# A change to a kernel

A Trainium2 kernel in raw Bass. Each change is traced through the code before it is run; then its result is given, and at the end why.

## The kernel

This version passes the check below. Parts that the changes do not touch are left out, as marked.

~~~python
from contextlib import ExitStack
import concourse.bass as bass
from concourse import mybir
F32 = mybir.dt.float32
F32R = mybir.dt.float32r
BF16 = mybir.dt.bfloat16
ALU = mybir.AluOpType
ACT = mybir.ActivationFunctionType
AX = mybir.AxisListType
P = 128
B, T, D = 2, 1024, 256
TT = B * T // P
BT = T // P
DC = D // P
HEADS, CON, ROPE = 16, 16, 32
HD = CON + ROPE
J = 4
G = HEADS // J
KVR, QR = 64, 128
E, F = 8, 256
FC = F // P
TOKH = 128
W = 512
FULL = 256
NW = B * T // W
BIG = float(2 ** 100)
LOWEST = -3.0e38
class Chain:
    def __init__(self, eng, sem, base=0):
        self.eng, self.sem, self.base, self.n = eng, sem, base, 0
    def did(self, ins):
        self.n += 1
        ins.then_inc(self.sem, 1)
        return ins
    def settle(self):
        self.eng.wait_ge(self.sem, self.base + self.n)
def head_start(eng, *sems):
    for s in sems:
        eng.sem_inc(s, 1)
def three(pe, out, stat, mov, first=True, last=True):
    (sh, sl), (mh, ml) = stat, mov
    pe.matmul(out, sh, mh, start=first, stop=False)
    pe.matmul(out, sh, ml, start=False, stop=False)
    return pe.matmul(out, sl, mh, start=False, stop=last)
def prepare(nc, d, k):
    with ExitStack() as ctx:
        def sb(name, shape, dt=F32):
            return ctx.enter_context(nc.sbuf_tensor(name, shape, dt))
        def sem(name):
            return ctx.enter_context(nc.semaphore(name))
# ... lines 51 to 82 left out
        ps = [ctx.enter_context(nc.psum_tensor(f"pa{i}", [P, W], F32)) for i in range(8)]
# ... lines 84 to 88 left out
        xn_ready, turned, xn_turned = (sem(n) for n in ("xn_ready", "turned", "xn_turned"))
# ... lines 90 to 94 left out
        with nc.Block() as block:
            @block.sync
            def _(sp):
# ... lines 98 to 101 left out
                sp.dma_start(w2[:], d["W2"]).then_inc(tok_w_in, 16)
                sp.dma_start(b2[:], d["b2"].rearrange("(p a) -> p a", a=1).to_broadcast([P, 1])).then_inc(tok_w_in, 16)
                sp.dma_start(xin[:], d["x"].rearrange("(t p) e -> p t e", p=P)).then_inc(x_in, 16)
                sp.dma_start(wq[:], d["W_q"].rearrange("(c p) r -> p c r", p=P)).then_inc(low_w_in, 16)
                sp.dma_start(wkv[:], d["W_kv"].rearrange("(c p) r -> p c r", p=P)).then_inc(low_w_in, 16)
                sp.dma_start(gkv[:], d["g_kv"].rearrange("(a r) -> a r", a=1).to_broadcast([P, KVR])).then_inc(low_w_in, 16)
                sp.dma_start(wkr[:], d["W_krope"].rearrange("(c p) n -> p c n", p=P)).then_inc(dec_w_in, 16)
                sp.dma_start(wqx[:, :, 0:J * ROPE], d["W_qrope"].rearrange("p (g n) -> p g n", g=G)).then_inc(dec_w_in, 16)
                sp.dma_start(wqx[:, :, J * ROPE:J * HD], d["W_qdec"].rearrange("p (g n) -> p g n", g=G)).then_inc(dec_w_in, 16)
                for r in range(2):
                    rows = slice(r * KVR, (r + 1) * KVR)
                    sp.dma_start(wkx[rows, :, 0:J * CON], d["W_kdec"].rearrange("p (g n) -> p g n", g=G)).then_inc(dec_w_in, 16)
                    sp.dma_start(wkx[rows, :, J * CON:], d["W_vdec"].rearrange("p (g n) -> p g n", g=G)).then_inc(dec_w_in, 16)
                sp.dma_start(k["cos"][:], d["cos"].rearrange("(t p) r -> p t r", p=P)).then_inc(tab_in, 16)
                sp.dma_start(k["sin"][:], d["sin"].rearrange("(t p) r -> p t r", p=P)).then_inc(tab_in, 16)
                sp.wait_ge(tab_in, 32)
            @block.gpsimd
            def _(pool):
# ... lines 120 to 130 left out
                                            base=0, pattern=[[1, P]], channel_multiplier=-1))
                step.did(pool.memset(lowrow[0:KVR, :], 0.0))
                step.settle()
                pool.tensor_copy(k["ident_b"][:], k["ident"][:])
                pool.tensor_copy(k["mask_qk"][:], mask1[:])
                pool.tensor_copy(k["mask_kq"][:], mask2[:]).then_inc(const_ready, 1)
                step.did(pool.memset(k["vst"][:], 0.0))
                step.settle()
                step.did(pool.memset(k["vst"][:, :, :, :, CON:CON + 1], 1.0))
                step.settle()
            def energies(pe, n):
                pe.wait_ge(hid_ready, n + 1)
                for i in range(4):
                    t = 4 * n + i
                    last = pe.matmul(ps[2][:, t:t + 1], hid[:, n % 2, i * P:(i + 1) * P], w2[:], start=True, stop=True)
                last.then_inc(en_ps, 1)
            @block.tensor
            def _(pe):
# ... lines 149 to 161 left out
                for n in range(NW):
                    pe.wait_ge(xn_ready, 4 * n + 4)
                    for c in range(DC):
# ... lines 165 to 167 left out
                        for i in range(4):
                            last = pe.transpose(ps[4 + m % 4][:, i * P:(i + 1) * P],
                                                xn[:, 4 * n + i, c * P:(c + 1) * P], k["ident"][:])
                        last.then_inc(turned, 1)
                pe.wait_ge(low_w_in, 48)
                for n in range(NW):
# ... lines 174 to 194 left out
            def _(act):
# ... lines 196 to 201 left out
                act.wait_ge(diff_ready, 1)
                act.activation(ex[:], de[:], ACT.Exp).then_inc(exp_ready, 1)
                act.wait_ge(var_ready, 1)
                act.activation(sd[:], ve[:], ACT.Sqrt).then_inc(sd_ready, 1)
                for n in range(NW):
                    for c in range(DC):
                        m = n * DC + c
                        act.wait_ge(turned, m + 1)
                        act.activation(k["xn"][:, c, n * W:(n + 1) * W], ps[4 + m % 4][:], ACT.Copy).then_inc(xn_turned, 1)
                for n in range(NW):
# ... lines 212 to 225 left out
            def _(dve):
# ... lines 227 to 248 left out
                step.settle()
                dve.tensor_scalar(ve[:], mv[:, :, 1], 1e-5, None, ALU.add).then_inc(var_ready, 1)
                dve.wait_ge(sd_ready, 1)
                step.did(dve.reciprocal(rstd[:], sd[:]))
                step.settle()
                for t in range(TT):
                    dve.tensor_scalar(xn[:, t, :], k["h"][:, t, :], mv[:, t, 0:1], rstd[:, t:t + 1],
                                      ALU.subtract, ALU.mult).then_inc(xn_ready, 1)
                dve.wait_ge(kv_sq, 2)
                step.did(dve.tensor_reduce(kvr[:], kvsq[:], AX.X, ALU.add))
                step.settle()
                dve.tensor_scalar(kvm[:], kvr[:], 1.0 / KVR, 1e-6, ALU.mult, ALU.add).then_inc(kv_mean, 1)
                dve.wait_ge(kv_sd, 1)
                step.did(dve.reciprocal(kvr[:], kvs[:]))
# ... lines 263 to 273 left out
                for n in range(NW):
                    dve.wait_ge(kv_hi, n + 1)
                    dve.scalar_tensor_tensor(out=kvtmp(k, n), in0=kvhi[:, n % 2, :].bitcast(F32), scalar=lowrow[:, 0:1],
                                             in1=ps[4 + n][:], op0=ALU.mult, op1=ALU.add).then_inc(kv_split, 1)
def kvtmp(k, n):
    return k["kv"][:, n * W:(n + 1) * W]
def chunks():
    for t in range(BT):
        for ck in range(t // 4 + 1):
            yield t, ck, min(W, (t + 1) * P - ck * W)
def steps():
    for c in range(BT // 4):
        for kt in range(4 * c + 4):
            yield c, kt, max(0, kt - 4 * c) * P
CH = list(chunks())
ST = list(steps())
NC, NS = len(CH), len(ST)
RAWS = 4
PROBS = 4
TILES = ((0, 3), (3, 6), (6, 8), (8, 8))
def slot(tiles):
    turns, pieces, projections = {1: 0, 3: 1}, {u: (2 * u - 6, 2 * u - 5) for u in range(3, 9)}, (4, 7, 10)
    where = dict(zip(projections, range(*tiles)))
    for u in range(NS):
        if u == NS - 2:
            yield "M", 0
        yield "S", u
        if u in turns:
            yield "T", turns[u]
        for x in pieces.get(u, ()):
            yield "X", x
        if u in where:
            yield "P", where[u]
        if u:
            yield "V", u - 1
    yield "V", NS - 1
    yield "O", 0
def slots(g, last):
    for b in range(B):
        half = g * 2 + b
        final = last and b == B - 1
        for j in range(J):
            more = not (final and j == J - 1)
            tiles = (0, 0) if final else TILES[j]
            ev = [e for e in slot(tiles) if more or e[0] not in "TXM"]
            yield half * J + j, half, j, b, ev
def attention(nc, k):
    with ExitStack() as ctx:
        def sb(name, shape, dt=F32):
            return ctx.enter_context(nc.sbuf_tensor(name, shape, dt))
        def sem(name):
            return ctx.enter_context(nc.semaphore(name))
        SCALE = float(1.0 / (float(HD) ** 0.5))
# ... lines 327 to 329 left out
        kraw = sb("kraw", [P, 2, J, HD])
        qd = sb("qd", [P, 2, BT, J, 2, HD])
        khl = sb("khl", [P, 2, BT, J, 2, HD], F32R)
        prob = sb("prob", [P, PROBS, W])
        mx = sb("mx", [P, 2, BT])
        mcol = sb("mcol", [P, 2, BT, 2], F32R)
        osb = sb("osb", [P, 2 * P])
        rcp = sb("rcp", [P, BT])
        kst, qa, qb = k["kst"], k["qa"], k["qb"]
        xn, qc, kv, vst, att = (k[n] for n in ("xn", "qc", "kv", "vst", "att"))
        ident, ident_b, mask_qk, mask_kq = (k[n] for n in ("ident", "ident_b", "mask_qk", "mask_kq"))
        prep = [ctx.enter_context(nc.psum_tensor(f"prep{i}", [P, W], F32)) for i in range(2)]
        mxp = [ctx.enter_context(nc.psum_tensor(f"mxp{i}", [P, W], F32)) for i in range(2)]
        sc = [ctx.enter_context(nc.psum_tensor(f"sc{i}", [P, W], F32)) for i in range(2)]
        acc = ctx.enter_context(nc.psum_tensor("acc", [P, W], F32))
        otr = ctx.enter_context(nc.psum_tensor("otr", [P, W], F32))
        (proj_done, raw_ready, arr_ready, k_turned, q_turned, kst_ready, qa_ready, qb_ready, max_ps, max_taken,
# ... lines 347 to 351 left out
        def next_half(g, b):
            return (g, 1) if b == 0 else (g + 1, 0)
        with nc.Block() as block:
            @block.tensor
            def _(pe):
                def project(g, b, n, t, turned):
                    if t >= 2:
                        pe.wait_ge(raw_ready, n * BT + (t - 1))
                    if turned is not None:
                        pe.wait_ge(kst_ready, 1 + turned)
                        pe.wait_ge(qb_ready, 1 + turned)
                    out = prep[t % 2]
                    tok = slice((b * BT + t) * P, (b * BT + t + 1) * P)
                    cols = bass.ds(g * J * ROPE, J * ROPE)
                    for c in range(DC):
                        pe.matmul(out[:, 0:J * ROPE], xn[:, c, tok], k["wkr"][:, c, cols], start=(c == 0), stop=(c == DC - 1))
                    pe.matmul(out[:, J * ROPE:J * (ROPE + HD)], qc[:, tok], k["wqx"][:, bass.ds(g, 1), :], start=True, stop=True)
                    pe.matmul(out[:, J * (ROPE + HD):7 * J * CON], kv[:, tok].bitcast(F32), k["wkx"][:, bass.ds(g, 1), :],
                              start=True, stop=True).then_inc(proj_done, 1)
                def turn(hd, j, b, hh, projected):
                    pe.wait_ge(raw_ready, projected)
                    pe.wait_ge(kst_ready, 1 + hd * 2 + hh)
                    for i in range(4):
                        last = pe.transpose(prep[0][0:2 * HD, i * P:(i + 1) * P],
                                            khl[:, b, 4 * hh + i, j].rearrange("p a r -> p (a r)").bitcast(F32), ident[:])
                    last.then_inc(k_turned, 1)
                    pe.wait_ge(qb_ready, 1 + hd * 2 + hh)
                    for i in range(4):
                        last = pe.transpose(prep[1][0:2 * HD, i * P:(i + 1) * P],
                                            qd[:, b, 4 * hh + i, j].rearrange("p a r -> p (a r)"), ident[:])
                    last.then_inc(q_turned, 1)
                def maximum(hd, r, x):
                    t, ck, w = CH[x]
                    pe.wait_ge(kst_ready, 1 + hd * 2 + (1 + t // 4))
                    pe.wait_ge(qb_ready, 1 + hd * 2 + (1 + t // 4))
                    if x < 2:
                        pe.wait_ge((mrow_ready, mrow2_ready)[x], 1 + hd)
                    else:
                        pe.wait_ge(max_taken, 1 + hd * NC + (x - 1))
                    out = mxp[x % 2]
                    q = slice(t * P, (t + 1) * P)
                    diagonal = ck == t // 4
                    full = max(w, FULL)
                    keys = kst[0:2 * HD, r, ck * W:ck * W + full]
                    pe.matmul(out[:, 0:full], qa[0:2 * HD, r, q], keys, start=True, stop=False)
                    last = pe.matmul(out[:, 0:full], qb[0:2 * HD, r, q], keys, start=False, stop=not diagonal)
                    if diagonal:
                        last = pe.matmul(out[:, w - P:w], ident_b[:], mask_qk[:], start=False, stop=True)
                    last.then_inc(max_ps, 1)
                def turn_maxima(hd, r):
                    pe.wait_ge(mcol_ready, hd + 1)
                    for hh in range(2):
                        for i in range(4):
                            last = pe.transpose(mxp[hh][0:2, i * P:(i + 1) * P],
                                                mcol[:, r, 4 * hh + i, :].bitcast(F32), ident[:])
                        last.then_inc(m_turned, 1)
                def score(hd, r, u):
                    c, kt, lo = ST[u]
                    if kt == 0:
                        pe.wait_ge((mrow_ready, mrow2_ready)[c], 1 + hd + 1)
                    pe.wait_ge(exp_done, 1 + hd * NS + (u - 1) if u else 1 + hd * NS)
                    left = min(lo, W - FULL)
                    q = slice(c * W + left, (c + 1) * W)
                    key = slice(kt * P, (kt + 1) * P)
                    out = sc[u % 2]
                    diagonal = kt >= 4 * c
                    pe.matmul(out[:, left:W], kst[:, r, key], qa[:, r, q], start=True, stop=False)
                    last = pe.matmul(out[:, left:W], kst[0:2 * HD, r, key], qb[0:2 * HD, r, q], start=False, stop=not diagonal)
                    if diagonal:
                        last = pe.matmul(out[:, lo:lo + P], ident_b[:], mask_kq[:], start=False, stop=True)
                    last.then_inc(score_ps, 1)
                def values(hd, j, b, u):
                    c, kt, lo = ST[u]
                    pe.wait_ge(exp_done, 1 + hd * NS + (u + 1))
                    if u == 0:
                        pe.wait_ge(o_taken, 1 + hd)
                    for i in range(lo // P, 4):
                        last = pe.matmul(acc[32 * i:32 * i + 32, c * P:(c + 1) * P], vst[:, b, kt, j, :],
                                         prob[:, u % PROBS, i * P:(i + 1) * P], start=(kt == 0), stop=(kt == 4 * c + i))
                    last.then_inc(av_done, 1)
                def turn_output(hd):
                    pe.wait_ge(o_taken, 1 + hd + 1)
                    pe.wait_ge(att_ready, 1 + hd)
                    for c in range(2):
                        last = pe.transpose(otr[:, c * P:(c + 1) * P], osb[:, c * P:(c + 1) * P], ident[:])
                    last.then_inc(o_turned, 1)
                def group(g, last):
                    for hd, half, j, b, events in slots(g, last):
                        ng, nb = next_half(g, b)
                        nj, tb = (j + 1, b) if j < J - 1 else (0, nb)
                        before = 0 if last and b == B - 1 else TILES[j][0]
                        for what, i in events:
                            if what == "S":
                                score(hd, j % 2, i)
                            elif what == "V":
                                values(hd, j, b, i)
                            elif what == "T":
                                if j == J - 1 and i == 0:
                                    pe.wait_ge(arr_ready, 1 + half * BT + 2 * BT)
                                turn(hd + 1, nj, tb, i, half * BT + (BT + before))
                            elif what == "X":
                                maximum(hd + 1, nj % 2, i)
                            elif what == "M":
                                turn_maxima(hd + 1, nj % 2)
                            elif what == "P":
                                project(ng, nb, half + 1, i, hd * 2 + 4)
                            else:
                                turn_output(hd)
                head_start(pe, k_turned, q_turned, av_done, o_turned)
                for t in range(BT):
                    project(0, 0, 0, t, None)
                pe.wait_ge(arr_ready, 1 + BT)
                for hh in range(2):
                    turn(0, 0, 0, hh, BT)
                for x in range(NC):
                    maximum(0, 0, x)
                turn_maxima(0, 0)
                with pe.Fori(0, G - 1) as g:
                    group(g, False)
                group(G - 1, True)
            @block.scalar
            def _(act):
                def take_raw(n, t):
                    act.wait_ge(proj_done, n * BT + (t + 1))
                    if not (isinstance(n, int) and n * BT + t < RAWS):
                        act.wait_ge(arr_ready, 1 + n * BT + (t + 1 - RAWS))
                    act.activation(raw[:, t % RAWS, :], prep[t % 2][:, 0:7 * J * CON], ACT.Copy).then_inc(raw_ready, 1)
                def operands(hd, r, hh):
                    cols = slice(hh * W, (hh + 1) * W)
                    act.wait_ge(k_turned, 1 + hd * 2 + (hh + 1))
                    if not (isinstance(hd, int) and hd < 2):
                        act.wait_ge(av_done, 1 + hd * NS - NS)
                    act.activation(kst[0:2 * HD, r, cols], prep[0][0:2 * HD, :], ACT.Copy).then_inc(kst_ready, 1)
                    act.wait_ge(q_turned, 1 + hd * 2 + (hh + 1))
                    act.activation(qa[0:2 * HD, r, cols], prep[1][0:2 * HD, :], ACT.Copy).then_inc(qa_ready, 1)
                def max_rows(hd, r):
                    act.wait_ge(m_turned, hd * 2 + 1)
                    act.activation(qa[2 * HD:2 * HD + 2, r, 0:W], mxp[0][0:2, :], ACT.Copy).then_inc(mrow_ready, 1)
                def exponential(hd, u):
                    lo = ST[u][2]
                    act.wait_ge(score_ps, hd * NS + (u + 1))
                    if not (isinstance(hd, int) and hd * NS + u < PROBS):
                        act.wait_ge(av_done, 1 + hd * NS + (max(0, u + 1 - PROBS)))
                    act.activation(prob[:, u % PROBS, lo:W], sc[u % 2][:, lo:W], ACT.Exp, scale=SCALE).then_inc(exp_done, 1)
                def group(g, last):
                    for hd, half, j, b, events in slots(g, last):
                        for what, i in events:
                            if what == "S":
                                exponential(hd, i)
                            elif what == "T":
                                operands(hd + 1, (j + 1) % 2, i)
                            elif what == "M":
                                max_rows(hd + 1, (j + 1) % 2)
                            elif what == "P":
                                take_raw(half + 1, i)
                head_start(act, kst_ready, exp_done, mrow_ready)
                for t in range(BT):
                    take_raw(0, t)
                for hh in range(2):
                    operands(0, 0, hh)
                max_rows(0, 0)
                with act.Fori(0, G - 1) as g:
                    group(g, False)
                group(G - 1, True)
            @block.gpsimd
            def _(pool):
                def arrange(n, b):
                    PSTEP = 2 * BT
                    if not (isinstance(n, int) and n < 2):
                        pool.wait_ge(k_turned, 1 + n * (2 * J) - 2 * J)
                        pool.wait_ge(q_turned, 1 + n * (2 * J) - 2 * J)
                        pool.wait_ge(av_done, 1 + n * (NS * J) - NS * J)
                    for t in range(BT):
                        u, w = t % 2, t % RAWS
                        pool.wait_ge(raw_ready, n * BT + (t + 1))
                        rope = raw[:, w, 0:2 * J * ROPE].rearrange("p (h r) -> p h r", r=ROPE)
                        cos = k["cos"][:, t:t + 1, :].to_broadcast([P, 2 * J, ROPE])
                        pool.tensor_tensor(roc[:, u], rope, cos, ALU.mult)
# ... lines 530 to 538 left out
                        pool.tensor_copy(vst[:, b, t, :, 0:CON],
                                         raw[:, w, v0:].rearrange("p (h r) -> p h r", r=CON)).then_inc(pool_step, 1)
                        pool.wait_ge(pool_step, n * PSTEP + (2 * t + 1))
                        for r in range(2):
                            pool.tensor_tensor(qd[:, b, t, :, r, CON:HD], roc[:, u, J:2 * J], ros[:, u, J:2 * J], ALU.add)
                        pool.tensor_tensor(kraw[:, u, :, CON:HD], roc[:, u, 0:J], ros[:, u, 0:J], ALU.add)
                        pool.tensor_tensor(khl[:, b, t, :, 0, CON:HD], roc[:, u, 0:J], ros[:, u, 0:J],
                                           ALU.add).then_inc(pool_step, 1)
                        pool.wait_ge(pool_step, n * PSTEP + (2 * t + 2))
                        pool.tensor_tensor(khl[:, b, t, :, 1, :], kraw[:, u], khl[:, b, t, :, 0, :].bitcast(F32),
# ... lines 549 to 556 left out
            def _(dve):
                def low_queries(hd, r, hh):
                    cols = slice(hh * W, (hh + 1) * W)
                    dve.wait_ge(qa_ready, hd * 2 + (hh + 1))
                    dve.tensor_tensor(qb[0:2 * HD, r, cols], prep[1][0:2 * HD, :],
                                      qa[0:2 * HD, r, cols].bitcast(F32), ALU.subtract).then_inc(qb_ready, 1)
                def maximum(hd, x):
                    t, ck, w = CH[x]
                    dve.wait_ge(max_ps, hd * NC + (x + 1))
                    dve.tensor_reduce(k["pmax"][:, ck, t:t + 1], mxp[x % 2][:, 0:w], AX.X, ALU.max).then_inc(max_taken, 1)
                def maxima(hd, r):
                    dve.wait_ge(max_taken, 1 + hd * NC + NC)
                    dve.tensor_tensor(mx[:, r], k["pmax"][:, 0, :], k["pmax"][:, 1, :], ALU.max).then_inc(dve_step, 1)
                    dve.wait_ge(dve_step, hd * 2 + 1)
                    dve.tensor_scalar(mcol[:, r, :, 0], mx[:, r], -1.0, None, ALU.mult).then_inc(dve_step, 1)
                    dve.wait_ge(dve_step, hd * 2 + 2)
                    dve.scalar_tensor_tensor(out=mcol[:, r, :, 1], in0=mx[:, r], scalar=-1.0,
                                             in1=mcol[:, r, :, 0].bitcast(F32), op0=ALU.mult, op1=ALU.subtract).then_inc(mcol_ready, 1)
                def max_rows(hd, r):
                    dve.wait_ge(m_turned, hd * 2 + 2)
                    dve.tensor_copy(qa[2 * HD:2 * HD + 2, r, W:2 * W], mxp[1][0:2, :]).then_inc(mrow2_ready, 1)
                def group(g, last):
                    for hd, half, j, b, events in slots(g, last):
                        for what, i in events:
                            if what == "T":
                                low_queries(hd + 1, (j + 1) % 2, i)
                            elif what == "X":
                                maximum(hd + 1, i)
                            elif what == "M":
                                maxima(hd + 1, (j + 1) % 2)
                                max_rows(hd + 1, (j + 1) % 2)
                        dve.wait_ge(av_done, 1 + hd * NS + NS)
                        dve.wait_ge(o_turned, 1 + hd)
                        dve.tensor_copy(osb[:], acc[:, 0:2 * P]).then_inc(o_taken, 1)
                        dve.wait_ge(o_turned, 1 + hd + 1)
                        o = otr[:, 0:2 * P].rearrange("p (t r) -> p t r", t=BT)
                        dve.wait_ge(att_ready, 1 + hd)
                        dve.reciprocal(rcp[:], o[:, :, CON]).then_inc(o_step, 1)
                        dve.wait_ge(o_step, hd + 1)
                        dst = att[:, b * BT:(b + 1) * BT, bass.ds((g * J + j) * CON, CON)]
                        dve.tensor_tensor(dst, o[:, :, 0:CON],
                                          rcp[:].rearrange("p (t a) -> p t a", a=1).to_broadcast([P, BT, CON]),
                                          ALU.mult).then_inc(att_ready, 1)
                head_start(dve, qb_ready, max_taken, mrow2_ready, o_taken, att_ready)
                for hh in range(2):
                    low_queries(0, 0, hh)
                for x in range(NC):
                    maximum(0, x)
                maxima(0, 0)
                max_rows(0, 0)
# ... lines 607 to 609 left out
def experts(nc, d, k):
    with ExitStack() as ctx:
        def sb(name, shape, dt=F32):
            return ctx.enter_context(nc.sbuf_tensor(name, shape, dt))
        def sem(name):
            return ctx.enter_context(nc.semaphore(name))
        att, h, ident = k["att"], k["h"], k["ident"]
# ... lines 617 to 638 left out
        R = {n: sb("r_" + n, [P, TT, E]) for n in ("lg", "ex", "p", "eq", "cd", "f1", "f2", "p2", "wd", "cb")}
        S = {n: sb("s_" + n, [P, TT]) for n in ("mx", "sum", "r", "m1", "m2", "c", "w1", "w2", "t")}
        rank = sb("rank", [P, E])
        M = {n: sb("m_" + n, [P, E, E]) for n in ("sim", "ms", "eq", "cd", "map", "id", "t")}
        V = {n: sb("v_" + n, [P, E]) for n in ("pres", "prim", "neg", "bs", "c", "go", "stay")}
# ... lines 644 to 646 left out
        ps = [ctx.enter_context(nc.psum_tensor(f"pc{i}", [P, W], F32)) for i in range(8)]
# ... lines 648 to 655 left out
        with nc.Block() as block:
            @block.sync
            def _(sp):
                sp.dma_start(wo[:], d["W_o"].rearrange("(c p) n -> p c n", p=P)).then_inc(wo_in, 16)
                sp.dma_start(gw[:], d["gateT"].rearrange("(c p) e -> p c e", p=P)).then_inc(gw_in, 16)
                sp.dma_start(M["sim"][:].rearrange("p a b -> p (a b)"),
                             d["sim"].rearrange("a b -> (a b)").rearrange("(o n) -> o n", o=1).to_broadcast([P, E * E])).then_inc(gw_in, 16)
                with sp.Fori(0, E // 2) as e2:
                    for u in range(2):
                        e = e2 * 2 + u
                        sp.wait_ge(w_split, 1 + e2 * 2)
                        sp.dma_start(gu[:, u], d["guT"][bass.ds(e, 1)].rearrange("o (c p) f -> p (o c) f", p=P)).then_inc(ex_in[u], 16)
                        sp.dma_start(dn[:, u], d["dnT"][bass.ds(e, 1)].rearrange("o (c p) f -> p (o c) f", p=P)).then_inc(ex_in[u], 16)
                sp.wait_ge(acc_done, 1 + E * NW)
                sp.dma_start(d["out"].rearrange("(t p) e -> p t e", p=P), h[:]).then_inc(out_done, 16)
# ... lines 671 to 688 left out
            def _(pe):
# ... lines 690 to 721 left out
                pe.wait_ge(const2, 2)
                pe.matmul(ps[5][:, 0:E], ones[:], V["pres"][:], start=True, stop=True).then_inc(pres_ps, 1)
                pe.wait_ge(cb_ready, 1)
                pe.wait_ge(y_lo, NW * DC)
# ... lines 726 to 738 left out
                def down(e, u, n):
                    it = e * NW + n
                    r = n % 2
                    pe.wait_ge(hml_ready, it * FC + FC)
                    pe.wait_ge(acc_done, 1 + it)
                    for i in range(4):
                        tok = slice(i * P, (i + 1) * P)
                        for fc in range(FC):
                            last = three(pe, ps[4 + i][:, 0:D], (hmh[:, r, fc, tok], hml[:, r, fc, tok]),
                                         (dnh[:, u, fc, :], dnl[:, u, fc, :]), fc == 0, fc == FC - 1)
                        last.then_inc(dn_ps, 1)
                def pair(e2, first):
                    for u in range(2):
                        for n in range(NW):
                            e = e2 * 2 + u
                            up(e, u, n)
                            if n:
                                down(e, u, n - 1)
                            elif not (first and u == 0):
                                down(e - 1, 1 - u, NW - 1)
# ... lines 759 to 761 left out
                down(E - 1, 1, NW - 1)
            @block.scalar
            def _(act):
                def high_weights(e2, u, first):
                    act.wait_ge(ex_in[u], e2 * 32 + 32)
                    if not first:
                        act.wait_ge(dn_ps, 1 + e2 * (8 * NW) + (u - 1) * (4 * NW))
                        act.wait_ge(w_split, 1 + e2 * 2 + (u - 1))
                    act.activation(guh[:, u], gu[:, u], ACT.Copy)
                    act.activation(dnh[:, u], dn[:, u], ACT.Copy).then_inc(w_hi, 1)
                for n in range(NW):
                    for c in range(DC):
                        m = n * DC + c
# ... lines 775 to 786 left out
                act.wait_ge(lg_max, 1)
                act.activation(R["ex"][:], R["lg"][:], ACT.Exp).then_inc(ex_ready, 1)
                def pair(e2, first, more):
                    for u in range(2):
                        for n in range(NW):
# ... lines 792 to 809 left out
            def _(dve):
                step = Chain(dve, dve_step)
                def did(ins):
                    step.did(ins)
                    step.settle()
                for t in range(TT):
                    dve.wait_ge(o_ps, t + 1)
                    dve.tensor_tensor(h[:, t, :], h[:, t, :], ps[4 + t % 4][:, 0:D], ALU.add).then_inc(h_ready, 1)
                dve.wait_ge(h_ready, TT)
                for t in range(TT):
# ... lines 820 to 823 left out
                step.settle()
                dve.tensor_scalar(ve[:], mv[:, :, 1], 1e-5, None, ALU.add).then_inc(var_ready, 1)
                dve.wait_ge(sd_ready, 1)
                did(dve.reciprocal(rstd[:], sd[:]))
                dve.wait_ge(at_turned, NW * DC)
                for t in range(TT):
                    dve.tensor_scalar(xn[:, t, :], h[:, t, :], mv[:, t, 0:1], rstd[:, t:t + 1],
                                      ALU.subtract, ALU.mult).then_inc(xn_ready, 1)
                for n in range(NW):
                    for c in range(DC):
# ... lines 834 to 837 left out
                def wide(s):
                    return S[s][:].rearrange("p (t a) -> p t a", a=1).to_broadcast([P, TT, E])
                def each(v):
                    return v[:].rearrange("p (a e) -> p a e", a=1).to_broadcast([P, TT, E])
# ... lines 842 to 850 left out
                def largest(src, m, f):
                    did(dve.tensor_reduce(S[m][:], R[src][:], AX.X, ALU.max))
                    did(dve.tensor_tensor(R["eq"][:], R[src][:], wide(m), ALU.is_equal))
                    did(dve.tensor_tensor(R["cd"][:], R["eq"][:], each(iot), ALU.mult))
                    did(dve.tensor_reduce(S["c"][:], R["cd"][:], AX.X, ALU.max))
                    did(dve.tensor_tensor(R[f][:], each(iot), wide("c"), ALU.is_equal))
# ... lines 857 to 868 left out
                def over_i(v):
                    return v[:].rearrange("p (a e) -> p a e", a=1).to_broadcast([P, E, E])
                def over_j(v):
                    return v[:].rearrange("p (e a) -> p e a", a=1).to_broadcast([P, E, E])
# ... lines 873 to 891 left out
                step.settle()
                dve.tensor_reduce(R["cb"][:], prod[:], AX.X, ALU.add).then_inc(cb_ready, 1)
                dve.wait_ge(cb_ready, 1)
                head_start(dve, hm_ready, acc_done)
                def gated(it, r):
                    for fc in range(FC):
                        dve.wait_ge(sg_ready, it * FC + (fc + 1))
                        dve.tensor_tensor(hm[:, r, fc, :], sg[:, r, fc, :], ps[2 * fc + 1][:], ALU.mult).then_inc(hm_ready, 1)
                    for fc in range(FC):
                        dve.wait_ge(hmh_ready, it * FC + (fc + 1))
                        dve.tensor_tensor(hml[:, r, fc, :], hm[:, r, fc, :], hmh[:, r, fc, :].bitcast(F32), ALU.subtract).then_inc(hml_ready, 1)
                def add_down(it, e, n):
                    for i in range(4):
                        t = 4 * n + i
                        dve.wait_ge(dn_ps, it * 4 + (i + 1))
                        last = dve.scalar_tensor_tensor(out=h[:, t, :], in0=ps[4 + i][:, 0:D],
                                                        scalar=R["cb"][:, t, bass.ds(e, 1)], in1=h[:, t, :],
                                                        op0=ALU.mult, op1=ALU.add)
                    last.then_inc(acc_done, 1)
                def pair(e2, first):
                    for u in range(2):
                        for n in range(NW):
                            it = e2 * (2 * NW) + (u * NW + n)
                            gated(it, n % 2)
                            if n:
                                add_down(it - 1, e2 * 2 + u, n - 1)
                            elif not (first and u == 0):
                                add_down(it - 1, e2 * 2 + (u - 1), NW - 1)
# ... lines 920 to 923 left out
def tower(nc, d):
    with ExitStack() as ctx:
        def sb(name, shape, dt=F32):
            return ctx.enter_context(nc.sbuf_tensor(name, shape, dt))
        k = {
            "h": sb("h", [P, TT, D]),
            "cos": sb("cos", [P, BT, ROPE]), "sin": sb("sin", [P, BT, ROPE]),
            "ident": sb("ident", [P, P]), "ident_b": sb("ident_b", [P, P], BF16),
            "mask_qk": sb("mask_qk", [P, P], BF16), "mask_kq": sb("mask_kq", [P, P], BF16),
            "pmax": sb("pmax", [P, 2, BT]),
        }
        with ExitStack() as inner:
            def sbi(name, shape, dt=F32):
                return inner.enter_context(nc.sbuf_tensor(name, shape, dt))
            att = sb("att", [P, TT, D])
# ... lines 939 to 952 left out
_WEIGHTS = ['L0_tok_W1', 'L0_tok_b1', 'L0_tok_W2', 'L0_tok_b2', 'L0_attn_W_kv', 'L0_attn_g_kv', 'L0_attn_W_kdec',
            'L0_attn_W_vdec', 'L0_attn_W_q', 'L0_attn_W_qdec', 'L0_attn_W_krope', 'L0_attn_W_qrope', 'L0_attn_W_o']
def kernel(**inputs):
# ... lines 956 to 973 left out
    d = {n: nc.dram_tensor("in_" + n, a.shape, mybir.dt.from_np(a.dtype), kind="ExternalInput").ap()
         for n, a in arrays.items()}
    d["out"] = nc.dram_tensor("out_h", (B * T, D), F32, kind="ExternalOutput").ap()
# ... lines 977 to 980 left out
~~~

## The check

Each version is built for the chip and then run in the instruction-level simulator with its race detector on. The run must end, and the outputs must be finite and agree with the reference within bounds. A version can fail by a data race, a semaphore race, a deadlock, NaN or inf, wrong values, a read of memory that it has not written, or a refusal by the build. The simulator fills memory that was never written with NaN and refuses most reads of bytes that still belong to an earlier tile. The race detector takes semaphore waits and drains, with what follows from them, as order. Queue order serves between TensorE's matmuls and transposes, except in the row-tile case below; on another engine it does not order a compute instruction's write after an earlier compute instruction's read, whatever the distance. It also counts as data races, when nothing orders them, two engines on one PSUM bank and 32-partition quadrant, reads included; two matmuls from different row tiles of one tiling mode into one bank and quadrant; and two Pool instructions in which different Q7 cores both read or both write the same 16 partitions, the cores being counted from each operand's start partition. A wait on an engine's compute instruction covers its earlier compute instructions. Most reads of SBUF or PSUM bytes last written under another tensor's name are refused, padding included.

## Change 1, to the kernel above

~~~diff
--- before.py
+++ after.py
@@ -134,6 +134,10 @@
                 pool.tensor_copy(k["ident_b"][:], k["ident"][:])
                 pool.tensor_copy(k["mask_qk"][:], mask1[:])
                 pool.tensor_copy(k["mask_kq"][:], mask2[:]).then_inc(const_ready, 1)
+                step.did(pool.tensor_tensor(k["fold"][:], k["ident"][:, 0:32], k["ident"][:, 32:64], ALU.add))
+                for i in range(2, 4):
+                    step.settle()
+                    step.did(pool.tensor_tensor(k["fold"][:], k["fold"][:], k["ident"][:, 32 * i:32 * i + 32], ALU.add))
                 step.did(pool.memset(k["vst"][:], 0.0))
                 step.settle()
                 step.did(pool.memset(k["vst"][:, :, :, :, CON:CON + 1], 1.0))
@@ -289,25 +293,18 @@
 ST = list(steps())
 NC, NS = len(CH), len(ST)
 RAWS = 4
-PROBS = 4
+PROBS = 8
 TILES = ((0, 3), (3, 6), (6, 8), (8, 8))
 def slot(tiles):
-    turns, pieces, projections = {1: 0, 3: 1}, {u: (2 * u - 6, 2 * u - 5) for u in range(3, 9)}, (4, 7, 10)
-    where = dict(zip(projections, range(*tiles)))
-    for u in range(NS):
-        if u == NS - 2:
-            yield "M", 0
-        yield "S", u
-        if u in turns:
-            yield "T", turns[u]
-        for x in pieces.get(u, ()):
-            yield "X", x
-        if u in where:
-            yield "P", where[u]
-        if u:
-            yield "V", u - 1
-    yield "V", NS - 1
-    yield "O", 0
+    first, after = tiles
+    order = """S2 T0 S3 P0 S4 X0 X1 V0 T1 S5 X2 X3 S6 X4 P1 S7 X5 S8 X6 X7 S9 P2 X8 X9 S10 X10 X11
+               V1 S11 M0 V2 N0 N1 O0"""
+    for event in order.split():
+        what, i = event[0], int(event[1:])
+        if what != "P":
+            yield what, i
+        elif first + i < after:
+            yield what, first + i
 def slots(g, last):
     for b in range(B):
         half = g * 2 + b
@@ -315,7 +312,7 @@
         for j in range(J):
             more = not (final and j == J - 1)
             tiles = (0, 0) if final else TILES[j]
-            ev = [e for e in slot(tiles) if more or e[0] not in "TXM"]
+            ev = [e for e in slot(tiles) if more or e[0] not in "NTXM"]
             yield half * J + j, half, j, b, ev
 def attention(nc, k):
     with ExitStack() as ctx:
@@ -333,11 +330,11 @@
         prob = sb("prob", [P, PROBS, W])
         mx = sb("mx", [P, 2, BT])
         mcol = sb("mcol", [P, 2, BT, 2], F32R)
-        osb = sb("osb", [P, 2 * P])
+        osb = sb("osb", [P, 2, W])
         rcp = sb("rcp", [P, BT])
         kst, qa, qb = k["kst"], k["qa"], k["qb"]
         xn, qc, kv, vst, att = (k[n] for n in ("xn", "qc", "kv", "vst", "att"))
-        ident, ident_b, mask_qk, mask_kq = (k[n] for n in ("ident", "ident_b", "mask_qk", "mask_kq"))
+        ident, ident_b, mask_qk, mask_kq, fold = (k[n] for n in ("ident", "ident_b", "mask_qk", "mask_kq", "fold"))
         prep = [ctx.enter_context(nc.psum_tensor(f"prep{i}", [P, W], F32)) for i in range(2)]
         mxp = [ctx.enter_context(nc.psum_tensor(f"mxp{i}", [P, W], F32)) for i in range(2)]
         sc = [ctx.enter_context(nc.psum_tensor(f"sc{i}", [P, W], F32)) for i in range(2)]
@@ -409,7 +406,8 @@
                     c, kt, lo = ST[u]
                     if kt == 0:
                         pe.wait_ge((mrow_ready, mrow2_ready)[c], 1 + hd + 1)
-                    pe.wait_ge(exp_done, 1 + hd * NS + (u - 1) if u else 1 + hd * NS)
+                    if not (isinstance(hd, int) and hd * NS + u < 2):
+                        pe.wait_ge(exp_done, 1 + hd * NS + (u - 1))
                     left = min(lo, W - FULL)
                     q = slice(c * W + left, (c + 1) * W)
                     key = slice(kt * P, (kt + 1) * P)
@@ -420,41 +418,49 @@
                     if diagonal:
                         last = pe.matmul(out[:, lo:lo + P], ident_b[:], mask_kq[:], start=False, stop=True)
                     last.then_inc(score_ps, 1)
-                def values(hd, j, b, u):
-                    c, kt, lo = ST[u]
-                    pe.wait_ge(exp_done, 1 + hd * NS + (u + 1))
-                    if u == 0:
-                        pe.wait_ge(o_taken, 1 + hd)
-                    for i in range(lo // P, 4):
-                        last = pe.matmul(acc[32 * i:32 * i + 32, c * P:(c + 1) * P], vst[:, b, kt, j, :],
-                                         prob[:, u % PROBS, i * P:(i + 1) * P], start=(kt == 0), stop=(kt == 4 * c + i))
+                def values(hd, r, j, b, v):
+                    for i in range(4):
+                        c, kt, lo = ST[4 * v + i]
+                        if i == 0:
+                            pe.wait_ge(exp_done, 1 + hd * NS + (4 * v + 4))
+                            if v < 2:
+                                pe.wait_ge(o_taken, 1 + hd * 2 + v)
+                        last = pe.matmul(acc[32 * i:32 * i + 32, lo:W], vst[:, b, kt, j, :],
+                                         prob[:, (4 * r + 4 * v + i) % PROBS, lo:W], start=(v < 2), stop=(v != 1))
                     last.then_inc(av_done, 1)
                 def turn_output(hd):
-                    pe.wait_ge(o_taken, 1 + hd + 1)
+                    pe.wait_ge(o_taken, 1 + hd * 2 + 2)
                     pe.wait_ge(att_ready, 1 + hd)
-                    for c in range(2):
-                        last = pe.transpose(otr[:, c * P:(c + 1) * P], osb[:, c * P:(c + 1) * P], ident[:])
+                    for t in range(BT):
+                        rows = 32 * (t + 1) if t < 4 else P
+                        last = pe.matmul(otr[:, t * 32:(t + 1) * 32], osb[0:rows, t // 4, (t % 4) * P:(t % 4 + 1) * P],
+                                         fold[0:rows, :], start=True, stop=True)
                     last.then_inc(o_turned, 1)
                 def group(g, last):
                     for hd, half, j, b, events in slots(g, last):
                         ng, nb = next_half(g, b)
                         nj, tb = (j + 1, b) if j < J - 1 else (0, nb)
-                        before = 0 if last and b == B - 1 else TILES[j][0]
+                        projected = half * BT + BT + (0 if last and b == B - 1 else TILES[j][0])
+                        turned = hd * 2 + 2
                         for what, i in events:
                             if what == "S":
                                 score(hd, j % 2, i)
                             elif what == "V":
-                                values(hd, j, b, i)
+                                values(hd, j % 2, j, b, i)
+                            elif what == "N":
+                                score(hd + 1, nj % 2, i)
                             elif what == "T":
                                 if j == J - 1 and i == 0:
                                     pe.wait_ge(arr_ready, 1 + half * BT + 2 * BT)
-                                turn(hd + 1, nj, tb, i, half * BT + (BT + before))
+                                turn(hd + 1, nj, tb, i, projected)
+                                turned = turned + 1
                             elif what == "X":
                                 maximum(hd + 1, nj % 2, i)
                             elif what == "M":
                                 turn_maxima(hd + 1, nj % 2)
                             elif what == "P":
-                                project(ng, nb, half + 1, i, hd * 2 + 4)
+                                project(ng, nb, half + 1, i, turned)
+                                projected = projected + 1
                             else:
                                 turn_output(hd)
                 head_start(pe, k_turned, q_turned, av_done, o_turned)
@@ -466,6 +472,8 @@
                 for x in range(NC):
                     maximum(0, 0, x)
                 turn_maxima(0, 0)
+                for u in range(2):
+                    score(0, 0, u)
                 with pe.Fori(0, G - 1) as g:
                     group(g, False)
                 group(G - 1, True)
@@ -480,24 +488,26 @@
                     cols = slice(hh * W, (hh + 1) * W)
                     act.wait_ge(k_turned, 1 + hd * 2 + (hh + 1))
                     if not (isinstance(hd, int) and hd < 2):
-                        act.wait_ge(av_done, 1 + hd * NS - NS)
+                        act.wait_ge(av_done, 1 + hd * 3 - 3)
                     act.activation(kst[0:2 * HD, r, cols], prep[0][0:2 * HD, :], ACT.Copy).then_inc(kst_ready, 1)
                     act.wait_ge(q_turned, 1 + hd * 2 + (hh + 1))
                     act.activation(qa[0:2 * HD, r, cols], prep[1][0:2 * HD, :], ACT.Copy).then_inc(qa_ready, 1)
                 def max_rows(hd, r):
                     act.wait_ge(m_turned, hd * 2 + 1)
                     act.activation(qa[2 * HD:2 * HD + 2, r, 0:W], mxp[0][0:2, :], ACT.Copy).then_inc(mrow_ready, 1)
-                def exponential(hd, u):
+                def exponential(hd, r, u):
                     lo = ST[u][2]
                     act.wait_ge(score_ps, hd * NS + (u + 1))
-                    if not (isinstance(hd, int) and hd * NS + u < PROBS):
-                        act.wait_ge(av_done, 1 + hd * NS + (max(0, u + 1 - PROBS)))
-                    act.activation(prob[:, u % PROBS, lo:W], sc[u % 2][:, lo:W], ACT.Exp, scale=SCALE).then_inc(exp_done, 1)
+                    if u % 4 == 0 and not (isinstance(hd, int) and hd * NS + u == 0):
+                        act.wait_ge(av_done, hd * 3 + u // 4)
+                    act.activation(prob[:, (4 * r + u) % PROBS, lo:W], sc[u % 2][:, lo:W], ACT.Exp, scale=SCALE).then_inc(exp_done, 1)
                 def group(g, last):
                     for hd, half, j, b, events in slots(g, last):
                         for what, i in events:
                             if what == "S":
-                                exponential(hd, i)
+                                exponential(hd, j % 2, i)
+                            elif what == "N":
+                                exponential(hd + 1, (j + 1) % 2, i)
                             elif what == "T":
                                 operands(hd + 1, (j + 1) % 2, i)
                             elif what == "M":
@@ -510,6 +520,8 @@
                 for hh in range(2):
                     operands(0, 0, hh)
                 max_rows(0, 0)
+                for u in range(2):
+                    exponential(0, 0, u)
                 with act.Fori(0, G - 1) as g:
                     group(g, False)
                 group(G - 1, True)
@@ -520,7 +532,7 @@
                     if not (isinstance(n, int) and n < 2):
                         pool.wait_ge(k_turned, 1 + n * (2 * J) - 2 * J)
                         pool.wait_ge(q_turned, 1 + n * (2 * J) - 2 * J)
-                        pool.wait_ge(av_done, 1 + n * (NS * J) - NS * J)
+                        pool.wait_ge(av_done, 1 + n * (3 * J) - 3 * J)
                     for t in range(BT):
                         u, w = t % 2, t % RAWS
                         pool.wait_ge(raw_ready, n * BT + (t + 1))
@@ -575,29 +587,37 @@
                 def max_rows(hd, r):
                     dve.wait_ge(m_turned, hd * 2 + 2)
                     dve.tensor_copy(qa[2 * HD:2 * HD + 2, r, W:2 * W], mxp[1][0:2, :]).then_inc(mrow2_ready, 1)
+                def take_output(hd, c):
+                    dve.wait_ge(av_done, 1 + hd * 3 + (c * 2 + 1))
+                    if c == 0:
+                        dve.wait_ge(o_turned, 1 + hd)
+                    dve.tensor_copy(osb[:, c, :], acc[:]).then_inc(o_taken, 1)
+                def divide(hd, g, j, b):
+                    dve.wait_ge(o_turned, 1 + hd + 1)
+                    o = otr[:, 0:BT * 32].rearrange("p (t r) -> p t r", t=BT)
+                    dve.wait_ge(att_ready, 1 + hd)
+                    dve.reciprocal(rcp[:], o[:, :, CON]).then_inc(o_step, 1)
+                    dve.wait_ge(o_step, hd + 1)
+                    dst = att[:, b * BT:(b + 1) * BT, bass.ds((g * J + j) * CON, CON)]
+                    dve.tensor_tensor(dst, o[:, :, 0:CON],
+                                      rcp[:].rearrange("p (t a) -> p t a", a=1).to_broadcast([P, BT, CON]),
+                                      ALU.mult).then_inc(att_ready, 1)
                 def group(g, last):
                     for hd, half, j, b, events in slots(g, last):
                         for what, i in events:
-                            if what == "T":
+                            if what == "V" and i != 1:
+                                take_output(hd, i // 2)
+                            elif what == "O":
+                                divide(hd, g, j, b)
+                            elif what == "T":
                                 low_queries(hd + 1, (j + 1) % 2, i)
                             elif what == "X":
                                 maximum(hd + 1, i)
                             elif what == "M":
                                 maxima(hd + 1, (j + 1) % 2)
                                 max_rows(hd + 1, (j + 1) % 2)
-                        dve.wait_ge(av_done, 1 + hd * NS + NS)
-                        dve.wait_ge(o_turned, 1 + hd)
-                        dve.tensor_copy(osb[:], acc[:, 0:2 * P]).then_inc(o_taken, 1)
-                        dve.wait_ge(o_turned, 1 + hd + 1)
-                        o = otr[:, 0:2 * P].rearrange("p (t r) -> p t r", t=BT)
-                        dve.wait_ge(att_ready, 1 + hd)
-                        dve.reciprocal(rcp[:], o[:, :, CON]).then_inc(o_step, 1)
-                        dve.wait_ge(o_step, hd + 1)
-                        dst = att[:, b * BT:(b + 1) * BT, bass.ds((g * J + j) * CON, CON)]
-                        dve.tensor_tensor(dst, o[:, :, 0:CON],
-                                          rcp[:].rearrange("p (t a) -> p t a", a=1).to_broadcast([P, BT, CON]),
-                                          ALU.mult).then_inc(att_ready, 1)
-                head_start(dve, qb_ready, max_taken, mrow2_ready, o_taken, att_ready)
+                dve.memset(acc[:], 0.0).then_inc(o_taken, 1)
+                head_start(dve, qb_ready, max_taken, mrow2_ready, att_ready)
                 for hh in range(2):
                     low_queries(0, 0, hh)
                 for x in range(NC):
@@ -765,7 +785,7 @@
                 def high_weights(e2, u, first):
                     act.wait_ge(ex_in[u], e2 * 32 + 32)
                     if not first:
-                        act.wait_ge(dn_ps, 1 + e2 * (8 * NW) + (u - 1) * (4 * NW))
+                        act.wait_ge(dn_ps, e2 * (8 * NW) + (u - 1) * (4 * NW))
                         act.wait_ge(w_split, 1 + e2 * 2 + (u - 1))
                     act.activation(guh[:, u], gu[:, u], ACT.Copy)
                     act.activation(dnh[:, u], dn[:, u], ACT.Copy).then_inc(w_hi, 1)
@@ -929,6 +949,7 @@
             "h": sb("h", [P, TT, D]),
             "cos": sb("cos", [P, BT, ROPE]), "sin": sb("sin", [P, BT, ROPE]),
             "ident": sb("ident", [P, P]), "ident_b": sb("ident_b", [P, P], BF16),
+            "fold": sb("fold", [P, 32]),
             "mask_qk": sb("mask_qk", [P, P], BF16), "mask_kq": sb("mask_kq", [P, P], BF16),
             "pmax": sb("pmax", [P, 2, BT]),
         }
~~~

### Trace

**Step 1. The diff in order.**
- prepare, Pool: three adds build `k["fold"]` [128,32] from `ident`.
- `PROBS` 4→8. `slot` becomes a fixed list S2…O0 with N0 and N1. The filter is now "NTXM".
- `osb` [128,2,512]; `fold` is unpacked.
- `score`: no exp wait for the first two steps. `values` runs in blocks of four steps over `acc` (semaphores `o_taken`, `av_done`). `turn_output` is eight matmuls into `otr`.
- PE group: running `projected` and `turned`; prologue scores 0 and 1.
- ACT: new `av_done` waits and `prob` slots. Pool: `av_done` at 3 per head.
- DVE: `take_output`, `divide`, and a memset of `acc` in place of the `o_taken` head start.
- experts: the `dn_ps` wait is one lower.
- tower: the `fold` buffer.

**Step 2. fold.** The settle after the `lowrow` memset already guards the read of `ident` by the `ident_b` copy, so it guards the first add. Each later add follows `step.settle()`, as the Trainium skill's GPSIMD page demands where Pool reads fresh data. Columns 0:32, 32:64, 64:96 and 96:128 are summed, so fold[p,m]=1 where p%32=m. The last add is settled by the settle after the `vst` memset. All operands are fp32 SBUF.

**Step 3. Space.** Growth is 8 KiB for `prob`, 3 KiB for `osb`, 128 B for `fold`. With inferred shapes for hidden buffers, attention comes to about 190 KiB against roughly 208 usable. An exact total cannot be formed, but the margin is not close.

**Step 4. Arithmetic of values.** `ST` has 12 steps: c=0 has lo 0,128,256,384; c=1 has kt 0..3 at lo 0, then kt 4..7 at lo 0,128,256,384. V0 puts kt=i in quadrant i, columns lo:512, start. V1 puts kt=i over 0:512, start, no stop. V2 adds kt=4+i at lo:512. V1 set the bits of all columns per quadrant, so V2 accumulates. Quadrant 1, columns 0:128 see no stop, but the PSUM page says `last_mm` has no effect on hardware, and for the simulator `score`'s diagonal matmul in the passing kernel already stops only 128 columns.

**Step 5. Are unwritten columns used?** After V0, quadrant 3 columns 0:384 are the memset zeros (head 0) or old finite values. `turn_output` takes `rows = 32 * (t + 1)` for t<4: t=0 uses quadrant 0 only, t=2 quadrants 0..2, exactly those with lo ≤ 128t. For t≥4 all rows were written by V1. The result is [token, 32] at column 32t, which matches `divide`'s view. All eight matmuls start at row 0, so no two different row tiles of one mode meet in `otr`, and their columns are disjoint.

**Step 6. acc and osb handshakes.** The memset raises `o_taken` to 1. Head 0: V0 waits 1, V1 waits 2 (c=0 copied), the fold waits 3. Head 1: V0 waits 3, V1 4. `take_output` waits `av_done` 1+3hd+1 and 1+3hd+3, the counts after V0 and V2. It overwrites `osb` only after `o_turned` 1+hd, the previous fold; the c=1 copy follows that same wait. `otr` is rewritten after `att_ready` 1+hd. Nothing is left open.

**Step 7. prob slots.** Global step 12hd+u mod 8 equals (4(hd%2)+u)%8, matching writer and reader. The block with index q=3hd+u//4 reuses that of q−2, whose completion count with the head start is q, and the wait is `hd * 3 + u // 4`=q. For hd=0: u=4 waits 1 (met), u=8 waits 2 (V0). For N0, q=3(hd+1), so V1 of hd, which PE issued earlier. u not divisible by four follows the same wait.

**Step 8. sc banks.** S2 of head 0 waits `exp_done` 2, exp 0 done. N0 waits 12(hd+1), which is the count after exp 10, the last user of `sc[0]`. N1 waits one more, exp 11. Steps 0 and 1 of head 0 touch fresh banks. N0's `mrow_ready` wait is hd+3, met by M0 of head hd+1. S4 waits `mrow2_ready`, signalled in the same M0.

**Step 9. prep banks under T0 P0 T1 P1 P2.** P0 has turned=2hd+3 and waits 2hd+4, the `kst_ready`/`qb_ready` count after T0 including the head start. T1 waits raw_ready base+1, P0's copy, because `projected` rose. P1 waits 2hd+5, after T1. For j=1 the tiles are 3,4,5: tile 4 waits raw 8n+3, tile 2 taken; tile 5 waits 8n+4, tile 3 taken. For j=2 the third P is filtered, and for j=3 all are; `projected` then starts at its final value. On the last half it starts at 8half+8, which is the total.

**Step 10. kst, qa, vst reuse.** `operands(hd')` waits 1+3(hd'−1), V2 of hd'−2; all its scores were issued earlier on PE, where the TensorE page says matmuls complete in order. `arrange(n)` waits 1+12(n−1), all values of half n−2. Parts of `arrange` are left out; the printed wait suffices.

**Step 11. Could the new order deadlock?** Take a middle head. PE V0 needs exps 0..3; ACT does S2, T0, S3, whose inputs precede V0. DVE does T0, X0, X1, then take c=0, all produced by PE up to V0. V1 needs that copy and exps 4..7. ACT S8 needs V0, issued before S8. M0 on DVE precedes the V2 copy; on PE, M0 precedes V2 too. PE N0 waits for ACT M0, which follows only S11. O0 needs the V2 copy. X4 needs the second half of queries, and T1 comes earlier. In the last head N, T, X, M vanish on every engine together. No cycle appears.

**Step 12. Experts.** Does `dn_ps` carry a head start that the lower wait would need? `add_down` waits `it * 4 + (i + 1)` with no extra 1 before reading the bank, so the count is bare. Each expert gives 16. For e=2·e2+u the new wait is 16(e−1), exactly all of `down` through e−2, the last reader of slot u; `up(e-2)` precedes it on PE. The old wait was one stricter than needed. The hidden low-weight code presumably follows `w_hi`; its lines are left out.

**Step 13. Weighing.** No fault is found. The riskiest new access is the reuse of `acc` across V0, V1 and the next head, with stale columns copied along; `pe.wait_ge(o_taken, 1 + hd * 2 + v)` and the `rows` bound close it. The forecast is a pass, with residual doubt over hidden lines.

Verdict before the run: it passes the check (chance of passing: 88 in 100).

### Result

The version passed the check.

## Why change 1 passed

A near version deadlocked:

~~~text
DeadlockException: Deadlock detected!
simulate(): machine quiescent with 14 timeline(s) still parked — deadlock:
  Core 0: ACT waits for PE, PE waits for ACT.
  The program has branches, so an instruction said to be still to come may never run.
  Core 0: ACT is stuck at I-20130 (FusedRegOps, just before kernel.py:483): proj_done (Sem130) is 8 and must be >= 9. PE I-691 (Matmult, kernel.py:366) would add 1, but comes 8 instructions after I-19507, where PE is stuck; 2
~~~

From that version to this one:

~~~diff
--- before.py
+++ after.py
@@ -441,5 +441,6 @@
                         ng, nb = next_half(g, b)
                         nj, tb = (j + 1, b) if j < J - 1 else (0, nb)
-                        before = 0 if last and b == B - 1 else TILES[j][0]
+                        projected = half * BT + BT + (0 if last and b == B - 1 else TILES[j][0])
+                        turned = hd * 2 + 2
                         for what, i in events:
                             if what == "S":
@@ -452,5 +453,6 @@
                                 if j == J - 1 and i == 0:
                                     pe.wait_ge(arr_ready, 1 + half * BT + 2 * BT)
-                                turn(hd + 1, nj, tb, i, half * BT + (BT + before))
+                                turn(hd + 1, nj, tb, i, projected)
+                                turned = turned + 1
                             elif what == "X":
                                 maximum(hd + 1, nj % 2, i)
@@ -458,5 +460,6 @@
                                 turn_maxima(hd + 1, nj % 2)
                             elif what == "P":
-                                project(ng, nb, half + 1, i, hd * 2 + 4)
+                                project(ng, nb, half + 1, i, turned)
+                                projected = projected + 1
                             else:
                                 turn_output(hd)
@@ -496,6 +499,6 @@
                     lo = ST[u][2]
                     act.wait_ge(score_ps, hd * NS + (u + 1))
-                    if u % 4 == 0 and not isinstance(hd, int) or u == 2:
-                        act.wait_ge(av_done, 1 + hd * 3 + max(0, u // 4 - 1))
+                    if u % 4 == 0 and not (isinstance(hd, int) and hd * NS + u == 0):
+                        act.wait_ge(av_done, hd * 3 + u // 4)
                     act.activation(prob[:, (4 * r + u) % PROBS, lo:W], sc[u % 2][:, lo:W], ACT.Exp, scale=SCALE).then_inc(exp_done, 1)
                 def group(g, last):
~~~

The easiest place to break was the new order `S2 T0 S3 P0 S4 X0 X1 V0 T1`, which puts the first projection between the two turns. `project` waits for `kst_ready` and `qb_ready` at `1 + turned`. Only T0 has run by P0, so at head 0 `kst_ready` stands at 1 (head start) + 2 (prologue) + 1 = 4. This version starts from `turned = hd * 2 + 2` and adds one per T, so P0 waits for 4.

The near version passed `hd * 2 + 4` and so waited for 5. The fifth increment needs T1, which PE issues after P0. ACT's next event after S3 is `take_raw` for tile 0, which needs `proj_done` 9 (eight from the prologue). That is exactly the message: `proj_done` 8, must be >= 9, each engine waiting for the other. The instruction where PE is stuck is not printed; it is likely the `kst_ready` wait in P0.

The running `projected` closes a second hole, not run: with the fixed count, T1 could overwrite `prep[0]` before ACT had copied P0's tile. The deciding rule comes from the code: a wait must not count an event that its own queue issues later. The passing kernel could use `hd * 2 + 4` because both turns, after S1 and S3, came before its first projection after S4.

The trace in hindsight. The forecast was right. Step 9 decided it: it recounted P0 at 2hd+4, T1 at base+1 and P1 at 2hd+5, and these agree with the code and explain the near version's deadlock. Step 11 found no cycle, which the run confirms.

No count or conclusion is false, but step 2 overstates the GPSIMD page: it demands a wait where a different Q7 core wrote the partitions that are read, and in the `fold` adds, whose operands all start at partition 0, each core reads only its own. The counts in steps 6 to 8, 10 and 12 recompute as stated.

Step 12 ends on a guess about the low-weight code ("presumably follows `w_hi`"), and its bare `dn_ps` count is inferred from `add_down`. Step 3 used inferred shapes, and steps 2 and 10 rest partly on left-out lines. The pass settles the space at the build, and for the simulator the reuse of `acc` with stale columns and the lowered `dn_ps` wait; it settles nothing about these two on the chip.

To carry over. When an event list shared by several engines is reordered, recount each wait threshold that assumed a number of earlier events, at its new place. Here that meant both the turns before a projection and the projections before a turn.
